# Attention with rotary embedding followed by a routed eight-expert feed-forward layer

A Trainium2 kernel in raw Bass, and a series of changes to it. Each change is traced through the code, then its result is given.

The kernel takes 64 tiles of 128 tokens through normalisation, attention, expert routing, slot-wise expert matmuls and a final combine. `schedule()` builds one list, `ORDER`, and each engine walks it and runs only the branches for its own share of every entry. Normalisation goes by the groups in `GR` and the value and gate matmuls by the batches in `BT`, with matmul results in eight PSUM banks; for banks 4 to 7 the Tensor engine keeps the pending readers in the lists `b4` to `b7`. The engines are ordered by counting semaphores alone: each producer raises a count, and each consumer waits for a number, either fixed or computed from the entry's index.

## The inputs

The reference program's inputs, by name, type and shape:

~~~text
L0_attn_x: float32 [32, 256, 128]
L0_attn_Wqkv: float32 [384, 128]
L0_attn_Wproj: float32 [128, 128]
L0_attn_bproj: float32 [128]
L0_ffn_gate_w: float32 [8, 128]
L0_ffn_gate_b: float32 [8]
L0_ffn_w1: float32 [8, 128, 512]
L0_ffn_b1: float32 [8, 512]
L0_ffn_w2: float32 [8, 512, 128]
L0_ffn_b2: float32 [8, 128]
~~~

## The kernel

This version passes the check below. Parts that the changes do not touch are left out, as marked.

~~~python
import concourse.bass as bass
from concourse import mybir
from contextlib import ExitStack
NT = 64
NP = 32
NU = 4 * NP
NE = 8
SL = 256
NS = 64 + 7
CUT = 26
NW = 4
NV = 2
NQ = 4
GR = (0,) + tuple(range(4, NT + 1, 6))
BT = (0, 2) + tuple(range(4, NT + 1, 3))
NG = len(GR) - 1
NB = len(BT) - 1
W = 132
ROW0 = 2 + NS * SL
NZ = 22
NF = 16
AHEAD = 10
FIRST = -22
ROUTE = 18
def schedule():
    order = [("stats", 0), ("norm", 0), ("turn", 0), ("xt", 0), ("turn", 1), ("xt", 1), ("vg", 0), ("vput", 0), ("vstore", 0),
             ("stats", 1), ("norm", 1), ("vg", 1), ("vput", 1), ("vstore", 1), ("apply", 1)]
    middle = ((("add", 20), ("mput", 4), ("out", -4), ("residual", -8)), (("hi", 19), ("mget", 3)),
              (("rest", 18), ("norm_y", -6)), (("rope", 21), ("yT", -7), ("mid", 17)))
    late = ((("turn_qk", 20), ("lo", 16)), (("turn_o", -5), ("msplit", 7), ("write", 15), ("vload", 3)),
            (("qk", 22), ("turn_y", -6)), (("load", 13), ("proj", -7), ("turn_m", 5)))
    def norm_middle(q):
        i, k = divmod(q - FIRST, 4)
        for n, what in ((2 * i + 2, ("", "xt", "vput", "")[k]), (2 * i + 3, ("", "", "", "xt")[k]),
                        (2 * i + 1, ("vput", "", "", "")[k])):
            if what and 2 <= n < NB:
                order.append((what, n))
        if q == ROUTE + 5 or q == ROUTE + 6:
            order.append(("route", q - ROUTE - 1))
    def norm_late(q):
        i, k = divmod(q - FIRST, 4)
        for n, what in ((2 * i + 2, ("turn", "vg", "vstore", "")[k]), (2 * i + 3, ("", "", "turn", "vg")[k]),
                        (2 * i + 1, ("vstore", "", "", "")[k])):
            if what and 2 <= n < NB:
                order.append((what, n))
        if k == 1 and i + 2 < NG:
            order.extend([("stats", i + 2), ("norm", i + 2)])
        if k == 2 and i + 2 < NG:
            order.append(("apply", i + 2))
        if (q - FIRST) % 2 == 0 and 4 + (q - FIRST) // 2 < NG:
            order.append(("xload", 4 + (q - FIRST) // 2))
        if q - FIRST in (4, 5, 6):
            order.append(("bias", q - FIRST - 4))
        if q == ROUTE + 4 or q == ROUTE + 5:
            order.append(("count", q - ROUTE - 4))
        if ROUTE <= q < ROUTE + 4 or ROUTE + 7 <= q < ROUTE + 10:
            order.append(("route", q - ROUTE - (q > ROUTE + 3)))
    def put(stages, q):
        order.extend((what, (q + d) // 4) for what, d in stages[q % 4] if 0 <= (q + d) // 4 < NP)
    def pieces(k):
        return [k] if 0 <= k < 10 else [n for n in (2 * k - 10, 2 * k - 9) if n < NP] if k >= 10 else []
    moved = 0
    routed = ROUTE + 10
    for q in range(FIRST, NU + 12):
        if q == 4 * CUT + 1:
            for i in range(3):
                order.extend([("eload", i), ("wload", i)])
            order.extend([("etr", 0), ("etr", 1), ("up", 0)])
            for i in range(NS):
                if i + 3 < NS:
                    order.extend([("eload", i + 3), ("wload", i + 3)])
                if i + 2 < NS:
                    order.append(("etr", i + 2))
                if i + 1 < NS:
                    order.append(("up", i + 1))
                order.append(("down", i))
        if 0 <= q < NU:
            order.append(("scoresT", q))
        if 0 <= q - 1 < NU:
            order.append(("pv", q - 1))
        norm_middle(q)
        put(middle, q)
        if 0 <= q + AHEAD < NU:
            order.append(("scores", q + AHEAD))
        put(late, q)
        norm_late(q)
        if 0 <= q - FIRST - 6 < NZ:
            order.append(("clear", q - FIRST - 6))
        while moved < 2 * NT and moved * (4 * CUT - routed) < 2 * NT * (q - routed):
            order.append(("scatter", moved // 2, moved % 2, q + AHEAD))
            moved += 1
        k = q - (4 * CUT + 2)
        for n in pieces(k):
            order.append(("fetch", n))
        for n in pieces(k - 3):
            order.append(("combine", n))
            if (CUT + n) % NP < CUT:
                order.append(("store", (CUT + n) % NP))
        if (q - 8) % 4 == 0 and CUT <= (q - 8) // 4 < NP:
            order.append(("store", (q - 8) // 4))
    return order
def attention_moe_kernel(nc, x, wqkv, wproj, bproj, gate_w, gate_b, w1, b1, w2, b2, cf, cb, out):
    f32 = mybir.dt.float32
    bf16 = mybir.dt.bfloat16
    i32 = mybir.dt.int32
    ALU = mybir.AluOpType
    ACT = mybir.ActivationFunctionType
    AX = mybir.AxisListType
    P = 128
    F = 512
    NEG = -3.0e38
    EPS = 1e-5
    SCALE = 8.0 ** -0.5
    ORDER = schedule()
    SC0, ST0 = 4 * CUT + 1 + AHEAD, 4 * CUT + 1
    Dst = [nc.dram_tensor(f"stack_{i}", (2, 6, P, 256), bf16).ap() for i in range(3)]
    Vd = nc.dram_tensor("values", (NT * P, 384), f32).ap()
    Md = nc.dram_tensor("maxima", (2, 3 * 32, P), bf16).ap()
    Xs = nc.dram_tensor("slots_x", (NS * SL, W), f32).ap()
    b1t = nc.dram_tensor("bias_1", (NE, P, 4), f32).ap()
    Ys = nc.dram_tensor("chosen_y", (ROW0 + 2 * NT * 128, P), f32).ap()
    ctx = ExitStack()
    with ctx:
        def sb(name, shape, dt=f32):
            return ctx.enter_context(nc.sbuf_tensor(name, shape, dt))
# ... lines 126 to 129 left out
        wq_s = sb("wq_s", [P, 256])
        wv_s = sb("wv_s", [P, NE, 17])
        wp_s = sb("wp_s", [P, P])
        gw_s = sb("gw_s", [P, NE])
        bp_s = sb("bp_s", [P, P])
        gb_s = sb("gb_s", [P, NE])
        cf_s = sb("cf_s", [P, 128 + 1024 + 8 + NS + NT + 2 * NS])
        cb_s = sb("cb_s", [P, 6 * 128], bf16)
        identf = cf_s[:, 0:128]
        cosT = cf_s[:, 128:640]
        sinT = cf_s[:, 640:1152]
        iota8 = cf_s[:, 1152:1160]
        starts = cf_s[:, 1160:1160 + NS]
        first_row = cf_s[:, 1160 + NS:1160 + NS + NT]
        spare = cf_s[:, 1160 + NS + NT:].rearrange("p (i a) -> p i a", a=2)
        identb = cb_s[:, 0:128]
        unit = cb_s[:, 128:256]
# ... lines 147 to 160 left out
        QK = sb("QK", [P, NQ, 2, 8 * 256], bf16)
        V = sb("V", [P, NV, 3, 8, 48])
# ... lines 163 to 167 left out
        PT = sb("PT", [P, 2, 1024])
# ... lines 169 to 183 left out
        G = sb("G", [P, NT * NE])
# ... lines 185 to 187 left out
        oh2 = hb[:, 1, 2:4, :].rearrange("p a b -> p (a b)")
        wv_f = PT[:, 1, 512:640]
        cb_f = hb[:, 1, :, :].rearrange("p a b -> p (a b)")[:, 0:768]
        Mb = sb("Mb", [P, NT * NE], bf16)
# ... lines 192 to 205 left out
        ps = ctx.enter_context(nc.psum_tensor("ps", [P, 8, 512], f32))
        def semaphore(name):
            return ctx.enter_context(nc.semaphore(name))
        d_i, d_q, d_c, d_k, d_z = (semaphore(n) for n in ("d_i", "d_q", "d_c", "d_k", "d_z"))
        d_vs = [semaphore(f"d_vs{i}") for i in range(2)]
        d_vl = [semaphore(f"d_vl{i}") for i in range(NV)]
        d_b, d_bt, e_bt, a_bt, v_wv = (semaphore(n) for n in ("d_b", "d_bt", "e_bias", "a_bias", "v_wv"))
        d_x = [semaphore(f"d_x{g}") for g in range(NG)]
        d_sc = [semaphore(f"d_sc{i}") for i in range(2)]
        d_w = [semaphore(f"d_w{i}") for i in range(3)]
        d_r = [semaphore(f"d_r{i}") for i in range(NQ)]
        d_m = [semaphore(f"d_m{i}") for i in range(2)]
        d_v = [semaphore(f"d_v{i}") for i in range(2)]
        d_e = [semaphore(f"d_e{i}") for i in range(4)]
        d_ew = [semaphore(f"d_ew{i}") for i in range(NW)]
        d_ey = [semaphore(f"d_ey{i}") for i in range(4)]
        d_g = [semaphore(f"d_g{i}") for i in range(NF)]
        d_o, d_one = semaphore("d_o"), semaphore("d_one")
        e_xt, e_vg, e_rt, e_qk, e_qt, e_sc, e_mt, e_st = (semaphore("e_" + n) for n in (
            "xt", "values", "route", "qk", "qkT", "scores", "maxT", "scoresT"))
        e_pv, e_ot, e_yt, e_pr, e_xs, e_up, e_dn = (semaphore("e_" + n) for n in (
            "pv", "outT", "yT", "proj", "slotT", "up", "down"))
        v_init, v_bst, v_stat, v_nrm, v_xn, v_gate, v_rt, v_rs = (semaphore("v_" + n) for n in (
            "init", "bnstats", "stat", "norm", "xn", "gate", "route", "slots"))
        v_rb, v_rc, v_rr, v_mx, v_ms, v_rd, v_ys, v_att = (semaphore("v_" + n) for n in (
            "rope_b", "rope", "rest", "max", "msplit", "recip", "y", "attention"))
        v_xs, v_to, v_wt, v_y, v_row, v_cmb = (semaphore("v_" + n) for n in (
            "slotT", "slot_row", "slot_weight", "expert", "row", "combine"))
        a_xn, a_xt, a_px, a_vp, a_hi, a_mid, a_mt = (semaphore("a_" + n) for n in (
            "xn", "xnT", "gate_exp", "values", "hi", "mid", "maxT"))
        a_exp, a_os, a_yt, a_gel = (semaphore("a_" + n) for n in ("exp", "out", "yT", "gelu"))
        p_init, p_cb, p_nrm, p_xn, p_lo, p_b, p_cmb = (semaphore("p_" + n) for n in (
            "init", "const", "norm", "xn", "lo", "bias", "combine"))
        block = ctx.enter_context(nc.Block())
        LOADS_Q = 3 * 16
        LOADS_C = 2 * 16
        LOADS_K = 3 * 16
        ROUTED_POS, ROUTED_TE = 26, 34
        PNRM = 14
        ON_POOL, ON_ACT = (0, 3, 4), (1, 2, 5)
        xv = x.rearrange("(t p) c -> p t c", p=P)
        zv = Xs.rearrange("(p j) c -> p (j c)", p=P).rearrange("p (n f) -> n p f", n=NZ)
        ZF = NS * SL // P * W // NZ
        yv = Ys[ROW0:, :].rearrange("(t p a) c -> p t a c", p=P, a=2)
        ov_ = out.rearrange("(t p) c -> p t c", p=P)
        def xn_ready(u):
            if u < 4:
                return v_xn, u + 1
            g, j = divmod(u - 4, 6)
            return (p_xn, 3 * g + ON_POOL.index(j) + 1) if j in ON_POOL else (a_xn, 3 * g + ON_ACT.index(j) + 1)
        def bank(n):
            return (7, 4)[n] if n < 2 else 6 - n % 2
        def batch(u):
            return u // 2 if u < 4 else (u - 4) // 3 + 2
        def v3(t):
            return t[:].rearrange("p (t e) -> p t e", e=NE)
        def b64(ap):
            return ap.unsqueeze(1).broadcast_to((P, NT, NE))
        def b8(ap):
            return ap.unsqueeze(2).broadcast_to((P, NT, NE))
        def qk_rows(i, g, n, s, hh, c0, w):
            return QK[64 * g:64 * g + n, s, i, hh * 256 + c0:hh * 256 + c0 + w]
        @block.sync
        def _(e):
            for g in range(4):
                e.dma_start(xr[:, GR[g]:GR[g + 1], :], xv[:, GR[g]:GR[g + 1], :]).then_inc(d_x[g], 16)
            for what, *a in ORDER:
                if what == "xload":
                    g = a[0]
                    e.dma_start(xr[:, GR[g]:GR[g + 1], :], xv[:, GR[g]:GR[g + 1], :]).then_inc(d_x[g], 16)
                elif what == "vstore":
                    n = a[0]
                    u0, m = BT[n], BT[n + 1] - BT[n]
                    e.wait_ge(a_vp, n + 1)
                    e.dma_start(Vd.rearrange("(t p) c -> p t c", p=P)[:, u0:u0 + m, :],
                                Vt[:, n % 2, 0:m, :, :].rearrange("p t n s -> p t (n s)")).then_inc(d_vs[n % 2], 16)
# ... lines 282 to 363 left out
                    b = a[0]
                    e.wait_ge(v_cmb, (b - CUT) % NP + 1)
                    e.wait_ge(v_att, b + 1)
                    e.dma_start(ov_[:, 2 * b:2 * b + 2, :], xr[:, 2 * b:2 * b + 2, :]).then_inc(d_o, 16)
            e.wait_ge(d_o, 16 * NP)
        @block.tensor
        def _(e):
            b4, b5, b6, b7 = [], [], [], []
            for what, *a in ORDER:
                if what == "turn":
                    n = a[0]
                    B = bank(n)
                    e.wait_ge(d_i, 16)
                    for sem, v in {4: b4, 5: b5, 6: b6, 7: b7}[B]:
                        e.wait_ge(sem, v)
                    for u in range(BT[n], BT[n + 1]):
                        e.wait_ge(*xn_ready(u))
                        j = u - BT[n]
                        k = e.transpose(ps[:, B, j * P:(j + 1) * P], xn[:, u, 0:P], identf)
                    k.then_inc(e_xt, 1)
                elif what == "vg":
                    n = a[0]
                    B = bank(n)
                    e.wait_ge(v_wv, 2)
                    e.wait_ge(a_xt, n + 1)
                    for u in range(BT[n], BT[n + 1]):
                        j = u - BT[n]
                        k = e.matmul(ps[:, B, j * 136:(j + 1) * 136], xnT[:, u * P:(u + 1) * P],
                                     wv_s[:].rearrange("p n c -> p (n c)"), start=True, stop=True, skip_group_check=True)
                    k.then_inc(e_vg, 1)
                    emptied = [(a_vp, n + 1)]
                    if B == 4:
                        b4 = emptied
                    elif B == 5:
                        b5 = emptied
                    elif B == 6:
                        b6 = emptied
                    else:
                        b7 = emptied
                elif what == "bias" and a[0] == 0:
                    e.wait_ge(d_i, 16)
                    e.wait_ge(d_b, 16)
                    for sem, v in b4:
                        e.wait_ge(sem, v)
                    for c in range(4):
                        k = e.transpose(ps[:, 4, c * NE:(c + 1) * NE], b1r[:, c * P:(c + 1) * P], identf[0:NE, 0:NE])
                    k.then_inc(e_bt, 1)
                    b4 = [(a_bt, 1)]
                elif what == "count":
                    e.wait_ge(p_cb, 1)
                    e.wait_ge(v_rt, 13)
                    for sem, v in b6:
                        e.wait_ge(sem, v)
                    e.matmul(ps[:, 6, :], onesb if a[0] else upper, Mb[:], start=True, stop=True,
                             skip_group_check=True).then_inc(e_rt, 1)
                    b6 = [(v_rt, 18 if a[0] else 14)]
                elif what == "qk":
                    b = a[0]
                    for sem, v in b5:
                        e.wait_ge(sem, v)
                    e.wait_ge(a_xt, batch(2 * b + 1) + 1)
                    e.wait_ge(d_q, LOADS_Q)
                    for t in range(2):
                        c0 = (2 * b + t) * P
                        k = e.matmul(ps[:, 5, t * 256:(t + 1) * 256], xnT[:, c0:c0 + P], wq_s[:, 0:256], start=True,
                                     stop=True, skip_group_check=True)
                    k.then_inc(e_qk, 1)
                    b5 = [(v_rb, b + 1)]
                elif what == "turn_qk":
                    b = a[0]
                    e.wait_ge(v_rc, b + 1)
                    for sem, v in b6:
                        e.wait_ge(sem, v)
                    for t in range(2):
                        for i in range(2):
                            k = e.transpose(ps[:, 6, i * 256 + t * P:i * 256 + (t + 1) * P],
                                            rc[:, t * 256 + i * P:t * 256 + (i + 1) * P], identf)
                    k.then_inc(e_qt, 1)
                    b6 = [(v_rr, b + 1)]
                elif what == "scores":
                    b, t, c = a[0] // 4, a[0] // 2 % 2, a[0] % 2
                    s = b % NQ
                    e.wait_ge(p_cb, 1)
                    e.wait_ge(d_r[s], 64 * (b // NQ + 1))
                    if a[0]:
                        e.wait_ge(v_mx, a[0])
                    if a[0] == SC0:
                        e.wait_ge(a_gel, 4 * NS)
                    for blk in range(2):
                        for g in range(2):
                            r, q0 = 64 * g, 64 * blk
                            e.matmul(ps[q0:q0 + 64, g, :].rearrange("p (h k) -> p h k", h=4), unit[r:r + 64, 0:64],
# ... lines 456 to 560 left out
                    if i < 2:
                        e.wait_ge(*((v_mx, SC0) if s == 0 else (a_exp, ST0)))
                    for c in range(4):
                        if i >= 2 and c % 2 == 0:
                            e.wait_ge(a_gel, 4 * (i - 2) + c + 2)
                        k = e.matmul(ps[:, 2 * s + c // 2, (c % 2) * SL:(c % 2 + 1) * SL], w1b[:, i % NW, c * P:(c + 1) * P],
                                     xsT[:, i % 3, :], start=True, stop=True, skip_group_check=True)
                        if c % 2:
                            k.then_inc(e_up, 1)
                elif what == "down":
                    i = a[0]
                    s = i % 2
                    bk = 4 + s
                    e.wait_ge(a_gel, 4 * i + 4)
                    for sem, v in (b5 if s else b4):
                        e.wait_ge(sem, v)
                    for j in range(2):
                        for c in range(4):
                            k = e.matmul(ps[:, bk, j * P:(j + 1) * P], hb[:, s, c, j * P:(j + 1) * P],
                                         w2b[:, i % NW, c * P:(c + 1) * P], start=c == 0, stop=c == 3,
                                         skip_group_check=True)
                    k.then_inc(e_dn, 1)
                    if s:
                        b5 = [(v_y, 3 * i + 1)]
                    else:
                        b4 = [(v_y, 3 * i + 1)]
        @block.vector
        def _(e):
            nrm = 0
            e.memset(zer[:], 0.0).then_inc(v_init, 1)
            for what, *a in ORDER:
                if what == "stats":
                    g = a[0]
                    e.wait_ge(d_x[g], 16)
                    for u in range(GR[g], GR[g + 1] + 1):
                        if u < GR[g + 1]:
                            if u >= 4:
                                e.wait_ge(v_stat, u - 3)
                            e.bn_stats(bst[:, u % 4, :], xr[:, u, :]).then_inc(v_bst, 1)
                        if u > GR[g]:
                            e.wait_ge(v_bst, u)
                            e.bn_aggr(mv[:, u - 1, :], bst[:, (u - 1) % 4, :]).then_inc(v_stat, 1)
                elif what == "norm":
                    g = a[0]
                    u0, u1 = GR[g], GR[g + 1]
                    y, a_, b_ = nw[:, 0, u0:u1], nw[:, 1, u0:u1], rs[:, u0:u1]
                    e.wait_ge(v_stat, u1)
                    e.tensor_scalar(a_, mv[:, u0:u1, 1], EPS, None, ALU.add).then_inc(v_nrm, 1)
                    nrm += 1
                    e.wait_ge(v_nrm, nrm)
                    e.tensor_scalar(y.bitcast(i32), a_.bitcast(i32), 1, None, ALU.logical_shift_right).then_inc(v_nrm, 1)
                    nrm += 1
                    e.wait_ge(v_nrm, nrm)
                    e.tensor_scalar(b_.bitcast(i32), y.bitcast(i32), -1.0, float(0x5f3759df), ALU.mult,
                                    ALU.add).then_inc(v_nrm, 1)
                    nrm += 1
                    if g:
                        continue
                    for _ in range(3):
                        e.wait_ge(v_nrm, nrm)
                        e.tensor_tensor(y, b_, b_, ALU.mult).then_inc(v_nrm, 1)
                        e.wait_ge(v_nrm, nrm + 1)
                        e.tensor_tensor(y, y, a_, ALU.mult).then_inc(v_nrm, 1)
                        e.wait_ge(v_nrm, nrm + 2)
                        e.tensor_scalar(y, y, -0.5, 1.5, ALU.mult, ALU.add).then_inc(v_nrm, 1)
                        e.wait_ge(v_nrm, nrm + 3)
                        e.tensor_tensor(b_, b_, y, ALU.mult).then_inc(v_nrm, 1)
                        nrm += 4
                    e.wait_ge(v_nrm, nrm)
                    for u in range(u0, u1):
                        e.tensor_scalar(xn[:, u, 0:P], xr[:, u, :], mv[:, u, 0:1], rs[:, u:u + 1], ALU.subtract,
                                        ALU.mult).then_inc(v_xn, 1)
                    e.wait_ge(d_q, LOADS_Q)
                    e.tensor_copy(wv_s[:, :, 0:16], wv_f.rearrange("p (n c) -> p n c", c=16)).then_inc(v_wv, 1)
                    e.tensor_copy(wv_s[:, :, 16], gw_s[:]).then_inc(v_wv, 1)
                elif what == "vput":
                    n = a[0]
                    u0, u1 = BT[n], BT[n + 1]
                    e.wait_ge(e_vg, n + 1)
                    e.wait_ge(d_c, LOADS_C)
                    e.tensor_tensor(G[:, u0 * NE:u1 * NE].rearrange("p (t e) -> p t e", e=NE),
                                    ps[:, bank(n), 0:(u1 - u0) * 136].rearrange("p (t e c) -> p t e c", c=17, e=NE)[
                                        :, :, :, 16], gb_s[:].unsqueeze(1).broadcast_to((P, u1 - u0, NE)),
                                    ALU.add).then_inc(v_gate, 1)
                elif what == "route":
                    part = a[0]
                    if part == 0:
                        e.wait_ge(v_gate, NB)
                        for i in range(2):
                            e.wait_ge(d_vs[i], 16 * (NB // 2))
                        e.wait_ge(p_cb, 1)
                        e.tensor_copy(xn[:, :, P], first_row).then_inc(v_row, 1)
                        e.tensor_scalar(c8[:, 5, :], iota8, -8.0, None, ALU.add).then_inc(v_rt, 1)
                        e.reduce_max(m1[:], v3(G), AX.X).then_inc(v_rt, 1)
                        e.wait_ge(v_rt, 2)
                        e.tensor_tensor(v3(t1), v3(G), b8(m1[:]), ALU.is_equal).then_inc(v_rt, 1)
                        e.wait_ge(v_rt, 3)
                        e.scalar_tensor_tensor(out=v3(t1), in0=v3(t1), scalar=-8.0, in1=b64(iota8), op0=ALU.mult,
                                               op1=ALU.add).then_inc(v_rt, 1)
                    elif part == 1:
                        e.wait_ge(v_rt, 4)
                        e.tensor_reduce(ix[:], v3(t1), AX.X, ALU.min).then_inc(v_rt, 1)
                        e.wait_ge(v_rt, 5)
                        e.tensor_scalar(xn[:, :, P + 1], ix[:], 8.0, None, ALU.add).then_inc(v_row, 1)
                        e.tensor_tensor(v3(oh1), b64(c8[:, 5, :]), b8(ix[:]), ALU.is_equal).then_inc(v_rt, 1)
                        e.wait_ge(v_rt, 6)
                        e.scalar_tensor_tensor(out=v3(t2), in0=v3(oh1), scalar=NEG, in1=v3(G), op0=ALU.mult,
                                               op1=ALU.add).then_inc(v_rt, 1)
                    elif part == 2:
                        e.wait_ge(v_rt, 7)
# ... lines 671 to 743 left out
                elif what == "rope":
                    b = a[0]
                    e.wait_ge(e_qk, b + 1)
                    e.wait_ge(d_c, LOADS_C)
                    if b:
                        e.wait_ge(v_rc, b)
# ... lines 750 to 826 left out
                        e.wait_ge(d_ey[i % 4], 32 * (i // 4))
                    e.tensor_tensor(to[:, i % 4, :], eq[:, i % 2, 0, :], spare[:, i, :], ALU.max).then_inc(v_to, 1)
                    e.tensor_tensor(wt[:, i % 4, :], eq[:, i % 2, 1, :], r[:, :, P + 3], ALU.add).then_inc(v_wt, 1)
                elif what == "down":
                    i = a[0]
                    s = i % 2
                    e.wait_ge(e_dn, i + 1)
                    e.wait_ge(p_b, i + 1)
                    if i >= 4:
                        e.wait_ge(d_ey[i % 4], 32 * (i // 4))
                    e.tensor_tensor(yb[:, i % 4, :, :], ps[:, 4 + s, 0:SL].rearrange("p (j d) -> p j d", j=2),
                                    b2b[:, i % NW, :].unsqueeze(1).broadcast_to((P, 2, P)), ALU.add).then_inc(v_y, 1)
                    e.wait_ge(v_y, 3 * i + 1)
                    e.wait_ge(v_wt, i + 1)
                    e.wait_ge(v_to, 3 * i + 3)
                    for j in range(2):
                        e.tensor_scalar(yb[:, i % 4, j, :], yb[:, i % 4, j, :], wt[:, i % 4, j:j + 1], None,
                                        ALU.mult).then_inc(v_y, 1)
                elif what == "combine":
                    b = (CUT + a[0]) % NP
                    e.wait_ge(p_cmb, a[0] + 1)
                    if b < CUT:
                        e.wait_ge(v_att, b + 1)
                    e.tensor_tensor(xr[:, 2 * b:2 * b + 2, :], xr[:, 2 * b:2 * b + 2, :], gy[:, a[0] % NF, :, 0, :],
                                    ALU.add).then_inc(v_cmb, 1)
        @block.scalar
        def _(e):
            e.dma_start(cf_s[:, 0:128], cf[:, 0:128]).then_inc(d_i, 16)
            e.dma_start(wq_s[:], wqkv[:, 0:256]).then_inc(d_q, 16)
            e.dma_start(wv_f, wqkv[:, 256:384]).then_inc(d_q, 16)
            e.dma_start(gw_s[:], gate_w).then_inc(d_q, 16)
            for o, i in ((gb_s[:], gate_b.partition_broadcast(P)), (cf_s[:, 128:], cf[:, 128:])):
                e.dma_start(o, i).then_inc(d_c, 16)
            for o, i in ((cb_f, cb), (wp_s[:], wproj), (bp_s[:], bproj.partition_broadcast(P))):
                e.dma_start(o, i).then_inc(d_k, 16)
            e.dma_start(b1r, b1).then_inc(d_b, 16)
            e.wait_ge(v_init, 1)
            e.activation(PT[:, 0, 0:8], zer[:, 0:8], ACT.Exp)
            e.wait_ge(p_cb, 1)
            for n in range(NQ):
                for g in range(2):
                    e.dma_start(QK[64 * g + 48:64 * g + 51, n, 1, :].rearrange("p (r c) -> p r c", c=P),
                                onesb[0:3, :].unsqueeze(1).broadcast_to((3, 16, P))).then_inc(d_one, 16)
            for what, *a in ORDER:
                if what == "apply":
                    g = a[0]
                    e.wait_ge(p_nrm, PNRM * g)
                    for j in ON_ACT:
                        u = GR[g] + j
                        e.activation(xn[:, u, 0:P], xr[:, u, :], ACT.Identity, bias=nb[:, u:u + 1],
                                     scale=rs[:, u:u + 1]).then_inc(a_xn, 1)
                elif what == "xt":
                    n = a[0]
                    e.wait_ge(e_xt, n + 1)
                    e.activation(xnT[:, BT[n] * P:BT[n + 1] * P], ps[:, bank(n), 0:(BT[n + 1] - BT[n]) * P],
                                 ACT.Copy).then_inc(a_xt, 1)
                elif what == "vput":
                    n = a[0]
                    m = BT[n + 1] - BT[n]
                    e.wait_ge(v_gate, n + 1)
                    e.wait_ge(p_init, 2)
                    if n >= 2:
                        e.wait_ge(d_vs[n % 2], 16 * (n // 2))
                    vo = Vt[:, n % 2, 0:m, :, :].rearrange("p t n (a s) -> p (t n) a s", s=16)
                    vi = ps[:, bank(n), 0:m * 136].rearrange("p (n c) -> p n c", c=17)[:, :, 0:16]
                    e.activation(vo[:, :, 0:3:2, 0:8], vi.rearrange("p n (a s) -> p n a s", s=8),
                                 ACT.Copy).then_inc(a_vp, 1)
                elif what == "bias" and a[0] == 1:
                    e.wait_ge(e_bt, 1)
                    e.activation(b1s[:].rearrange("p e c -> p c e"), ps[:, 4, 0:32].rearrange("p (c e) -> p c e", e=NE),
                                 ACT.Copy).then_inc(a_bt, 1)
                elif what == "route" and a[0] == 3:
                    e.wait_ge(v_rt, 12)
                    e.activation(pe_[:], pe_[:], ACT.Exp).then_inc(a_px, 1)
                elif what == "hi":
                    b = a[0]
                    e.wait_ge(e_qt, b + 1)
                    if b >= 2:
                        e.wait_ge(d_w[(b - 2) % 3], 96 * ((b - 2) // 3 + 1))
                    e.activation(sp[:, b % 2, :, 0, :], ps[:, 6, :].rearrange("p (a t) -> p a t", a=2),
                                 ACT.Copy).then_inc(a_hi, 1)
                elif what == "mid":
                    b = a[0]
                    e.wait_ge(v_rr, b + 1)
                    e.activation(sp[:, b % 2, :, 1, :], rr[:, b % 2, :].rearrange("p (a t) -> p a t", a=2),
                                 ACT.Copy).then_inc(a_mid, 1)
                elif what == "mput":
                    b = a[0]
                    s2 = b % 2
                    e.wait_ge(e_mt, b + 1)
# ... lines 917 to 962 left out
        def _(e):
# ... lines 964 to 970 left out
            for what, *a in ORDER:
                if what == "norm" and a[0] >= 1:
                    g = a[0]
                    u0, u1 = GR[g], GR[g + 1]
# ... lines 975 to 990 left out
                    e.tensor_scalar(n1, n1, -1.0, 0.0, ALU.mult, ALU.add).then_inc(p_nrm, 1)
                elif what == "apply":
                    g = a[0]
                    e.wait_ge(p_nrm, PNRM * g)
# ... lines 995 to 1033 left out
def _constants():
# ... lines 1035 to 1041 left out
    C = np.repeat(cos[:, d // 2], 16, axis=1)
    S = np.repeat(sin[:, d // 2] * sign, 16, axis=1)
    C = np.concatenate([C, C], 1).reshape(2, 128, 256).transpose(1, 0, 2).reshape(128, 512)
    S = np.concatenate([S, S], 1).reshape(2, 128, 256).transpose(1, 0, 2).reshape(128, 512)
    one = np.ones((128, 1), np.float32)
    cf = np.concatenate([np.eye(128, dtype=np.float32), C, S, one * np.arange(8, dtype=np.float32),
                         one * (256.0 * np.arange(71, dtype=np.float32)),
                         2.0 * (np.arange(64)[None, :] * 128 + np.arange(128)[:, None]) + ROW0,
# ... lines 1050 to 1059 left out
    cb = np.concatenate([np.eye(128), row == col, win, win0, up, np.ones((128, 128))], 1).astype(np.float32)
    return np.ascontiguousarray(cf.astype(np.float32)), np.ascontiguousarray(cb)
def kernel(**inputs):
    import numpy as _np
# ... lines 1064 to 1068 left out
    wq = _np.concatenate([wq[0].transpose(1, 0, 2).reshape(128, 128), wq[1].transpose(1, 0, 2).reshape(128, 128),
                          wq[2].reshape(128, 128)], 0).T
    cf, cb = _constants()
    arrays = {
        "x": g["L0_attn_x"].reshape(8192, 128), "wqkv": wq, "wproj": g["L0_attn_Wproj"].T,
        "bproj": g["L0_attn_bproj"], "gate_w": g["L0_ffn_gate_w"].T, "gate_b": g["L0_ffn_gate_b"],
        "w1": g["L0_ffn_w1"], "b1": g["L0_ffn_b1"], "w2": g["L0_ffn_w2"], "b2": g["L0_ffn_b2"], "cf": cf, "cb": cb}
    arrays = {"in_" + k: _np.ascontiguousarray(v) for k, v in arrays.items()}
    nc = _bacc.Bacc("TRN2", target_bir_lowering=False, num_devices=1)
    args = [nc.dram_tensor(k, a.shape, _mybir.dt.from_np(a.dtype), kind="ExternalInput").ap()
            for k, a in arrays.items()]
    o = nc.dram_tensor("out_0", (8192, 128), _mybir.dt.float32, kind="ExternalOutput").ap()
# ... lines 1081 to 1084 left out
~~~

## The check

Each version is built for the chip and then run in the instruction-level simulator with its race detector on. The run must end, and the outputs must be finite and agree with the reference within bounds. A version can fail by a data race (a PSUM bank conflict among them), a semaphore race, a deadlock, NaN or inf, wrong values, a read of memory that it has not written, or a refusal by the build. The simulator fills memory that was never written with NaN and refuses most reads of bytes that still belong to an earlier tile.

## Change 1, to the kernel above

~~~diff
--- before.py
+++ after.py
@@ -23,8 +23,10 @@
 FIRST = -22
 ROUTE = 18
 def schedule():
-    order = [("stats", 0), ("norm", 0), ("turn", 0), ("xt", 0), ("turn", 1), ("xt", 1), ("vg", 0), ("vput", 0), ("vstore", 0),
-             ("stats", 1), ("norm", 1), ("vg", 1), ("vput", 1), ("vstore", 1), ("apply", 1)]
+    order = [("stats", 0, p) for p in range(2)] + [("norm", 0), ("turn", 0), ("xt", 0), ("turn", 1), ("xt", 1)]
+    order += [("stats", 1, p) for p in range(3)] + [("norm", 1), ("vg", 0), ("vput", 0), ("vstore", 0), ("vg", 1),
+                                                    ("vput", 1), ("vstore", 1)]
+    order += [("apply", 1, j) for j in range(6)] + [("stats", 2, p) for p in range(3)] + [("norm", 2)]
     middle = ((("add", 20), ("mput", 4), ("out", -4), ("residual", -8)), (("hi", 19), ("mget", 3)),
               (("rest", 18), ("norm_y", -6)), (("rope", 21), ("yT", -7), ("mid", 17)))
     late = ((("turn_qk", 20), ("lo", 16)), (("turn_o", -5), ("msplit", 7), ("write", 15), ("vload", 3)),
~~~

The change rewrites the opening of `schedule()`, listing "stats" and "apply" entries with a piece index, reordering the first batches, and adding group 2's "stats" and "norm". Two things are to be checked: whether the engines' "stats" and "apply" branches do each tile's work once, in step with `v_bst` and `v_stat`, and whether "norm" for group 2 occurs once in `ORDER`, as the `PNRM * g` waits assume.

The Vector "stats" branch reads only `g = a[0]` and loops over the whole group, so ("stats", 0, 0) and ("stats", 0, 1) each run all four tiles of group 0. The first entry leaves `v_bst` at 4. The second rewrites `bst[:, 0, :]`, which is increment 5, then issues tile 1 and meets `e.wait_ge(v_bst, u)` with u = 1. Old increments satisfy it, and the largest earlier wait on `v_bst` was for 4, so `bn_aggr` reads `bst` with nothing ordering it after that write. The Trainium skill's VectorE page says issue order does not make a same-engine read after a write safe. Both writes store the same statistics, so on a chip this read would return the same bytes; the race rule is broken all the same.

ScalarE's "apply" also drops its index: six entries for group 1 raise `a_xn` by 18 instead of 3. ("norm", 2) occurs twice, because `norm_late` adds it again at q = -21, which spoils `PNRM * g`. Both faults stand later in `ORDER`, so the race on `bst` is met first.

Verdict: it fails with a data race.

Result: the version failed with a data race.

~~~text
RaceCondition: Single-core race (core 0)
READ(bst) without proper synchronization with prior op WRITE(bst) which is DVE instruction #10, but this READ is only synchronized with DVE instructions through #7.
Prior Instruction I-12746 : DVE BNStats wait:S[d_x0]>=16 out=[dt.float32@bst_set:[[24, 128], [1, 6]]] in=[dt.float32@xr_set:[[8192, 128], [1, 128]]]  update:S[v_bnstats]++1
Current Instruction I-12749 : DVE BNStatsAggregate wait:S[v_bnstats]>=1 out=[dt.float32@mv_set:[[128, 128], [1, 2]]] in=[dt.float32@bst_set:[[24, 128], [1, 6]]]  update:S[v_stat]++1
~~~

## Change 2, to the kernel above

~~~diff
--- before.py
+++ after.py
@@ -237,8 +237,7 @@
         p_init, p_cb, p_nrm, p_xn, p_lo, p_b, p_cmb = (semaphore("p_" + n) for n in (
             "init", "const", "norm", "xn", "lo", "bias", "combine"))
         block = ctx.enter_context(nc.Block())
-        LOADS_Q = 3 * 16
-        LOADS_C = 2 * 16
+        LOADS_C = 3 * 16
         LOADS_K = 3 * 16
         ROUTED_POS, ROUTED_TE = 26, 34
         PNRM = 14
@@ -391,7 +390,7 @@
                         k = e.matmul(ps[:, B, j * 136:(j + 1) * 136], xnT[:, u * P:(u + 1) * P],
                                      wv_s[:].rearrange("p n c -> p (n c)"), start=True, stop=True, skip_group_check=True)
                     k.then_inc(e_vg, 1)
-                    emptied = [(a_vp, n + 1)]
+                    emptied = [(a_vp, n + 1), (v_gate, n + 1)]
                     if B == 4:
                         b4 = emptied
                     elif B == 5:
@@ -422,7 +421,7 @@
                     for sem, v in b5:
                         e.wait_ge(sem, v)
                     e.wait_ge(a_xt, batch(2 * b + 1) + 1)
-                    e.wait_ge(d_q, LOADS_Q)
+                    e.wait_ge(d_q, 16)
                     for t in range(2):
                         c0 = (2 * b + t) * P
                         k = e.matmul(ps[:, 5, t * 256:(t + 1) * 256], xnT[:, c0:c0 + P], wq_s[:, 0:256], start=True,
@@ -588,6 +587,10 @@
         def _(e):
             nrm = 0
             e.memset(zer[:], 0.0).then_inc(v_init, 1)
+            e.wait_ge(d_q, 32)
+            e.tensor_copy(wv_s[:, :, 0:16], wv_f.rearrange("p (n c) -> p n c", c=16)).then_inc(v_wv, 1)
+            e.wait_ge(d_c, LOADS_C)
+            e.tensor_copy(wv_s[:, :, 16], gw_s[:]).then_inc(v_wv, 1)
             for what, *a in ORDER:
                 if what == "stats":
                     g = a[0]
@@ -630,14 +633,10 @@
                     for u in range(u0, u1):
                         e.tensor_scalar(xn[:, u, 0:P], xr[:, u, :], mv[:, u, 0:1], rs[:, u:u + 1], ALU.subtract,
                                         ALU.mult).then_inc(v_xn, 1)
-                    e.wait_ge(d_q, LOADS_Q)
-                    e.tensor_copy(wv_s[:, :, 0:16], wv_f.rearrange("p (n c) -> p n c", c=16)).then_inc(v_wv, 1)
-                    e.tensor_copy(wv_s[:, :, 16], gw_s[:]).then_inc(v_wv, 1)
                 elif what == "vput":
                     n = a[0]
                     u0, u1 = BT[n], BT[n + 1]
                     e.wait_ge(e_vg, n + 1)
-                    e.wait_ge(d_c, LOADS_C)
                     e.tensor_tensor(G[:, u0 * NE:u1 * NE].rearrange("p (t e) -> p t e", e=NE),
                                     ps[:, bank(n), 0:(u1 - u0) * 136].rearrange("p (t e c) -> p t e c", c=17, e=NE)[
                                         :, :, :, 16], gb_s[:].unsqueeze(1).broadcast_to((P, u1 - u0, NE)),
@@ -854,8 +853,7 @@
             e.dma_start(cf_s[:, 0:128], cf[:, 0:128]).then_inc(d_i, 16)
             e.dma_start(wq_s[:], wqkv[:, 0:256]).then_inc(d_q, 16)
             e.dma_start(wv_f, wqkv[:, 256:384]).then_inc(d_q, 16)
-            e.dma_start(gw_s[:], gate_w).then_inc(d_q, 16)
-            for o, i in ((gb_s[:], gate_b.partition_broadcast(P)), (cf_s[:, 128:], cf[:, 128:])):
+            for o, i in ((gw_s[:], gate_w), (gb_s[:], gate_b.partition_broadcast(P)), (cf_s[:, 128:], cf[:, 128:])):
                 e.dma_start(o, i).then_inc(d_c, 16)
             for o, i in ((cb_f, cb), (wp_s[:], wproj), (bp_s[:], bproj.partition_broadcast(P))):
                 e.dma_start(o, i).then_inc(d_k, 16)
@@ -883,7 +881,7 @@
                 elif what == "vput":
                     n = a[0]
                     m = BT[n + 1] - BT[n]
-                    e.wait_ge(v_gate, n + 1)
+                    e.wait_ge(e_vg, n + 1)
                     e.wait_ge(p_init, 2)
                     if n >= 2:
                         e.wait_ge(d_vs[n % 2], 16 * (n // 2))
~~~

The change builds `wv_s` at the head of the Vector stream, counts the `gw_s` load on `d_c`, and starts ScalarE's "vput" on `e_vg`. Two things are to be checked: whether `wq_s` has landed whenever "qk" passes its wait for 16 on `d_q`, and whether the ScalarE and VectorE reads of `bank(n)` in "vput" never touch one PSUM bank at the same time.

`d_q` now counts two loads, `wq_s` and `wv_f`, 32 in all, so 16 could mix increments of both. "qk" also waits for `a_xt` of at least 1. ScalarE's "xt" 0 raises that after `e_xt`, which "turn" 0 raises after waiting on `v_xn`. Vector raises `v_xn` in "norm" 0, behind `e.wait_ge(d_q, 32)` at the head of its in-order stream. Both loads have therefore landed before any "qk".

"vg" 0 writes `bank(0)`, which is 7, and raises `e_vg`. Vector's "vput" 0 waits for `e_vg` and reads column 16 of each 17 into `G`. ScalarE's "vput" 0 now waits for the same `e_vg` and for `p_init`, and reads columns 0 to 15 of each 17 in bank 7. Its `d_vs` wait starts at n = 2, and its latest links to Vector, through "xt" 1 and `e_vg`, reach only the fourth `v_xn`, before the read into `G`. The `v_gate` entry in `emptied` holds back only Tensor.

Nothing orders the two reads. The Trainium skill's PSUM page says such reads collide even on disjoint columns and mostly return wrong data.

Verdict: it fails with a data race.

Result: the version failed with a data race.

~~~text
PsumBankConflict: PSUM bank conflict (core 0): Activation READ(ps) and the earlier DVE READ(ps) both use PSUM bank 7, partitions 0-31, and nothing orders them: the earlier instruction is DVE instruction #31 and engine Activation is only synchronized with DVE instructions through #30. Two engines may not access one 2048-byte PSUM bank within the same 32-partition quadrant at the same time, reads included and whether or not their bytes overlap (here partitions 0-127 on DVE and 0-127 on Activation): the bank is one single-ported RAM per partition and the hardware does not arbitrate. On trn2 the NEFF runs to completion and NRT reports TRAINIUM_NC_ERROR_TYPE_PSUM_COLLISION (NRT_EXEC_COMPLETED_WITH_ERR, code 1004), a colliding read can return corrupted data and a colliding Activation or DVE write is mostly dropped; measured for every pairing of a PE write, an Activation read or write and a DVE read or write in one block, clean across quadrants and across banks. Order the two with a semaphore wait, or put them on different banks. (neuron-cc's scheduler fences such pairs, in a pass concourse does not run; Tile serializes the accesses to each PSUM bank.)
[cut]
~~~

## Change 3, to the kernel above

~~~diff
--- before.py
+++ after.py
@@ -23,8 +23,10 @@
 FIRST = -22
 ROUTE = 18
 def schedule():
-    order = [("stats", 0), ("norm", 0), ("turn", 0), ("xt", 0), ("turn", 1), ("xt", 1), ("vg", 0), ("vput", 0), ("vstore", 0),
-             ("stats", 1), ("norm", 1), ("vg", 1), ("vput", 1), ("vstore", 1), ("apply", 1)]
+    order = [("stats", 0, p) for p in range(2)] + [("norm", 0), ("turn", 0), ("xt", 0), ("turn", 1), ("xt", 1)]
+    order += [("stats", 1, p) for p in range(3)] + [("norm", 1), ("vg", 0), ("vput", 0), ("vstore", 0), ("vg", 1),
+                                                    ("vput", 1), ("vstore", 1)]
+    order += [("apply", 1, j) for j in range(6)] + [("stats", 2, p) for p in range(3)] + [("norm", 2)]
     middle = ((("add", 20), ("mput", 4), ("out", -4), ("residual", -8)), (("hi", 19), ("mget", 3)),
               (("rest", 18), ("norm_y", -6)), (("rope", 21), ("yT", -7), ("mid", 17)))
     late = ((("turn_qk", 20), ("lo", 16)), (("turn_o", -5), ("msplit", 7), ("write", 15), ("vload", 3)),
@@ -237,8 +239,7 @@
         p_init, p_cb, p_nrm, p_xn, p_lo, p_b, p_cmb = (semaphore("p_" + n) for n in (
             "init", "const", "norm", "xn", "lo", "bias", "combine"))
         block = ctx.enter_context(nc.Block())
-        LOADS_Q = 3 * 16
-        LOADS_C = 2 * 16
+        LOADS_C = 3 * 16
         LOADS_K = 3 * 16
         ROUTED_POS, ROUTED_TE = 26, 34
         PNRM = 14
@@ -422,7 +423,7 @@
                     for sem, v in b5:
                         e.wait_ge(sem, v)
                     e.wait_ge(a_xt, batch(2 * b + 1) + 1)
-                    e.wait_ge(d_q, LOADS_Q)
+                    e.wait_ge(d_q, 16)
                     for t in range(2):
                         c0 = (2 * b + t) * P
                         k = e.matmul(ps[:, 5, t * 256:(t + 1) * 256], xnT[:, c0:c0 + P], wq_s[:, 0:256], start=True,
@@ -588,6 +589,10 @@
         def _(e):
             nrm = 0
             e.memset(zer[:], 0.0).then_inc(v_init, 1)
+            e.wait_ge(d_q, 32)
+            e.tensor_copy(wv_s[:, :, 0:16], wv_f.rearrange("p (n c) -> p n c", c=16)).then_inc(v_wv, 1)
+            e.wait_ge(d_c, LOADS_C)
+            e.tensor_copy(wv_s[:, :, 16], gw_s[:]).then_inc(v_wv, 1)
             for what, *a in ORDER:
                 if what == "stats":
                     g = a[0]
@@ -630,14 +635,10 @@
                     for u in range(u0, u1):
                         e.tensor_scalar(xn[:, u, 0:P], xr[:, u, :], mv[:, u, 0:1], rs[:, u:u + 1], ALU.subtract,
                                         ALU.mult).then_inc(v_xn, 1)
-                    e.wait_ge(d_q, LOADS_Q)
-                    e.tensor_copy(wv_s[:, :, 0:16], wv_f.rearrange("p (n c) -> p n c", c=16)).then_inc(v_wv, 1)
-                    e.tensor_copy(wv_s[:, :, 16], gw_s[:]).then_inc(v_wv, 1)
                 elif what == "vput":
                     n = a[0]
                     u0, u1 = BT[n], BT[n + 1]
                     e.wait_ge(e_vg, n + 1)
-                    e.wait_ge(d_c, LOADS_C)
                     e.tensor_tensor(G[:, u0 * NE:u1 * NE].rearrange("p (t e) -> p t e", e=NE),
                                     ps[:, bank(n), 0:(u1 - u0) * 136].rearrange("p (t e c) -> p t e c", c=17, e=NE)[
                                         :, :, :, 16], gb_s[:].unsqueeze(1).broadcast_to((P, u1 - u0, NE)),
@@ -854,8 +855,7 @@
             e.dma_start(cf_s[:, 0:128], cf[:, 0:128]).then_inc(d_i, 16)
             e.dma_start(wq_s[:], wqkv[:, 0:256]).then_inc(d_q, 16)
             e.dma_start(wv_f, wqkv[:, 256:384]).then_inc(d_q, 16)
-            e.dma_start(gw_s[:], gate_w).then_inc(d_q, 16)
-            for o, i in ((gb_s[:], gate_b.partition_broadcast(P)), (cf_s[:, 128:], cf[:, 128:])):
+            for o, i in ((gw_s[:], gate_w), (gb_s[:], gate_b.partition_broadcast(P)), (cf_s[:, 128:], cf[:, 128:])):
                 e.dma_start(o, i).then_inc(d_c, 16)
             for o, i in ((cb_f, cb), (wp_s[:], wproj), (bp_s[:], bproj.partition_broadcast(P))):
                 e.dma_start(o, i).then_inc(d_k, 16)
~~~

The change lists "stats" and "apply" with piece indices, puts group 2's "stats" and "norm" in the opening, builds `wv_s` at the head of the Vector stream, and counts `gw_s` on `d_c`. Two things are to be checked: whether every group's "stats", "norm" and "apply" work runs once, as the semaphore counts assume, and whether `wq_s` has landed when "qk" passes `d_q` at 16.

Both ("stats", 0, 0) and ("stats", 0, 1) enter a Vector branch that uses only `g = a[0]`, and each issues `bn_stats` and `bn_aggr` for tiles 0 to 3. After the first, `v_bst` stands at 4. The second writes `bst[:, 0, :]` again as increment 5, and its `bn_aggr` of tile 0 waits only for `v_bst` of 1. No wait on `v_bst` so far exceeds 4, so that read of `bst` is unordered against the rewrite, and same-engine issue order does not cover it. The rewritten bytes are equal here, so a chip would not be harmed at this read; the race rule still fails it.

Later in `ORDER`, ("norm", 2) occurs again through `norm_late`, and "apply" 1 runs six times. The second entry of the list fails before either.

`d_q` counts two loads, 32 in all. "qk" waits for `a_xt`, which follows "turn" 0 and so `v_xn` from "norm" 0, behind Vector's `e.wait_ge(d_q, 32)`. `wq_s` has landed by then, so that place holds, but the race on `bst` remains.

Verdict: it fails with a data race.

Result: the version failed with a data race.

~~~text
RaceCondition: Single-core race (core 0)
READ(bst) without proper synchronization with prior op WRITE(bst) which is DVE instruction #12, but this READ is only synchronized with DVE instructions through #9.
Prior Instruction I-12750 : DVE BNStats wait:S[d_x0]>=16 out=[dt.float32@bst_set:[[24, 128], [1, 6]]] in=[dt.float32@xr_set:[[8192, 128], [1, 128]]]  update:S[v_bnstats]++1
Current Instruction I-12753 : DVE BNStatsAggregate wait:S[v_bnstats]>=1 out=[dt.float32@mv_set:[[128, 128], [1, 2]]] in=[dt.float32@bst_set:[[24, 128], [1, 6]]]  update:S[v_stat]++1
~~~

## Change 4, to the kernel above

~~~diff
--- before.py
+++ after.py
@@ -237,8 +237,7 @@
         p_init, p_cb, p_nrm, p_xn, p_lo, p_b, p_cmb = (semaphore("p_" + n) for n in (
             "init", "const", "norm", "xn", "lo", "bias", "combine"))
         block = ctx.enter_context(nc.Block())
-        LOADS_Q = 3 * 16
-        LOADS_C = 2 * 16
+        LOADS_C = 3 * 16
         LOADS_K = 3 * 16
         ROUTED_POS, ROUTED_TE = 26, 34
         PNRM = 14
@@ -391,7 +390,7 @@
                         k = e.matmul(ps[:, B, j * 136:(j + 1) * 136], xnT[:, u * P:(u + 1) * P],
                                      wv_s[:].rearrange("p n c -> p (n c)"), start=True, stop=True, skip_group_check=True)
                     k.then_inc(e_vg, 1)
-                    emptied = [(a_vp, n + 1)]
+                    emptied = [(a_vp, n + 1), (v_gate, n + 1)]
                     if B == 4:
                         b4 = emptied
                     elif B == 5:
@@ -422,7 +421,7 @@
                     for sem, v in b5:
                         e.wait_ge(sem, v)
                     e.wait_ge(a_xt, batch(2 * b + 1) + 1)
-                    e.wait_ge(d_q, LOADS_Q)
+                    e.wait_ge(d_q, 16)
                     for t in range(2):
                         c0 = (2 * b + t) * P
                         k = e.matmul(ps[:, 5, t * 256:(t + 1) * 256], xnT[:, c0:c0 + P], wq_s[:, 0:256], start=True,
@@ -588,6 +587,10 @@
         def _(e):
             nrm = 0
             e.memset(zer[:], 0.0).then_inc(v_init, 1)
+            e.wait_ge(d_q, 32)
+            e.tensor_copy(wv_s[:, :, 0:16], wv_f.rearrange("p (n c) -> p n c", c=16)).then_inc(v_wv, 1)
+            e.wait_ge(d_c, LOADS_C)
+            e.tensor_copy(wv_s[:, :, 16], gw_s[:]).then_inc(v_wv, 1)
             for what, *a in ORDER:
                 if what == "stats":
                     g = a[0]
@@ -630,14 +633,10 @@
                     for u in range(u0, u1):
                         e.tensor_scalar(xn[:, u, 0:P], xr[:, u, :], mv[:, u, 0:1], rs[:, u:u + 1], ALU.subtract,
                                         ALU.mult).then_inc(v_xn, 1)
-                    e.wait_ge(d_q, LOADS_Q)
-                    e.tensor_copy(wv_s[:, :, 0:16], wv_f.rearrange("p (n c) -> p n c", c=16)).then_inc(v_wv, 1)
-                    e.tensor_copy(wv_s[:, :, 16], gw_s[:]).then_inc(v_wv, 1)
                 elif what == "vput":
                     n = a[0]
                     u0, u1 = BT[n], BT[n + 1]
                     e.wait_ge(e_vg, n + 1)
-                    e.wait_ge(d_c, LOADS_C)
                     e.tensor_tensor(G[:, u0 * NE:u1 * NE].rearrange("p (t e) -> p t e", e=NE),
                                     ps[:, bank(n), 0:(u1 - u0) * 136].rearrange("p (t e c) -> p t e c", c=17, e=NE)[
                                         :, :, :, 16], gb_s[:].unsqueeze(1).broadcast_to((P, u1 - u0, NE)),
@@ -854,8 +853,7 @@
             e.dma_start(cf_s[:, 0:128], cf[:, 0:128]).then_inc(d_i, 16)
             e.dma_start(wq_s[:], wqkv[:, 0:256]).then_inc(d_q, 16)
             e.dma_start(wv_f, wqkv[:, 256:384]).then_inc(d_q, 16)
-            e.dma_start(gw_s[:], gate_w).then_inc(d_q, 16)
-            for o, i in ((gb_s[:], gate_b.partition_broadcast(P)), (cf_s[:, 128:], cf[:, 128:])):
+            for o, i in ((gw_s[:], gate_w), (gb_s[:], gate_b.partition_broadcast(P)), (cf_s[:, 128:], cf[:, 128:])):
                 e.dma_start(o, i).then_inc(d_c, 16)
             for o, i in ((cb_f, cb), (wp_s[:], wproj), (bp_s[:], bproj.partition_broadcast(P))):
                 e.dma_start(o, i).then_inc(d_k, 16)
~~~

The change builds `wv_s` at the head of the Vector stream, moves the `gw_s` load from `d_q` to `d_c`, and adds `v_gate` to the `emptied` list. Two things are to be checked: whether `wq_s` has landed whenever "qk" passes its wait for 16 on `d_q`, and whether the Vector waits on `d_q` and `d_c` before the loop cover every later read of `wv_f`, `gw_s` and `gb_s`.

Two loads raise `d_q`, `wq_s` and `wv_f`, for a total of 32. The wait for 16 in "qk" stands beside one for `a_xt` of at least 1. "xt" 0 raises `a_xt` after `e_xt`; "turn" 0 raises `e_xt` after waiting on `v_xn`; and "norm" 0 raises `v_xn` on Vector behind `e.wait_ge(d_q, 32)`. The Trainium skill calls the Vector queue strict FIFO, so `wq_s` has fully landed before any "qk".

The first `tensor_copy` reads `wv_f` after 32 on `d_q`. `LOADS_C` is 48, the sum of the `gw_s`, `gb_s` and `cf_s[:, 128:]` loads, and it stands ahead of the copy of `gw_s`. Vector's "vput" reads `gb_s` later in the same queue. "vg" waits for `v_wv` of 2, hence both copies. ScalarE issues these loads before its first wait, on `v_init`, and the `memset` raising that precedes Vector's waits, so no circle forms.

ScalarE's "vput" still waits for `v_gate`, which separates the two reads of `bank(n)`. The added `v_gate` entry only repeats what `a_vp` implies.

Verdict: it passes the check.

Result: the version passed the check.

## Change 5, on top of change 4

~~~diff
--- before.py
+++ after.py
@@ -390,7 +390,7 @@
                         k = e.matmul(ps[:, B, j * 136:(j + 1) * 136], xnT[:, u * P:(u + 1) * P],
                                      wv_s[:].rearrange("p n c -> p (n c)"), start=True, stop=True, skip_group_check=True)
                     k.then_inc(e_vg, 1)
-                    emptied = [(a_vp, n + 1), (v_gate, n + 1)]
+                    emptied = [(a_vp, n + 1)]
                     if B == 4:
                         b4 = emptied
                     elif B == 5:
~~~

The change drops the `v_gate` entry from the `emptied` list in the Tensor engine's "vg", leaving only `a_vp`. Two things are to be checked: whether `a_vp` reaching `n + 1` implies that the Vector "vput" has finished reading `bank(n)`, and whether the next Tensor write to each of these banks waits on the list held in `b4`, `b5`, `b6` or `b7`.

ScalarE's "vput" stands behind `e.wait_ge(v_gate, n + 1)`, and its activation is what raises `a_vp`. `v_gate` is raised by the Vector `tensor_tensor` that reads column 16 of each 17 in `bank(n)`, when that instruction completes. `schedule()` lists "vput" 0 and 1 in the opening, then `norm_middle` adds 2i + 2 at k = 2 and 2i + 1 at k = 0, so 2 to 21 follow once each in rising order. A count of n + 1 on `a_vp` thus means activation n is done, and it began after n + 1 Vector reads.

`bank(n)` is 7 for n = 0, 4 for n = 1, then 6 for even n and 5 for odd n, and "vg" stores `emptied` in the list of that bank. "turn" picks its list by `B`; "qk" waits on `b5`, "turn_qk" and "count" on `b6`, "bias" on `b4`, "down" on `b4` or `b5`.

Each wait on a list, `b7` included, is as strong as in the version it starts from, because the remaining `a_vp` entry implies the `v_gate` entry. Removing a wait adds no circle.

Verdict: it passes the check.

Result: the version passed the check.
